# Router gate in the FFN phase: column-tiled gate product and a fold matmul for the logits

A Trainium2 kernel in raw Bass, reviewed for correctness before it was run.

## The reference

~~~python
import numpy as np
import jax
import jax.numpy as jnp
def _softmax(x, axis=-1):
    return jax.nn.softmax(x, axis=axis)
def _gelu(x):
    return jax.nn.gelu(x, approximate=True)
def _silu(x):
    return jax.nn.silu(x)
def _sigmoid(x):
    return jax.nn.sigmoid(x)
def _layernorm(x, axis=-1, eps=1e-05):
    m = jnp.mean(x, axis=axis, keepdims=True)
    v = jnp.var(x, axis=axis, keepdims=True)
    return (x - m) / jnp.sqrt(v + eps)
def _scatter_add(tgt, idx, src, axis=0):
    return tgt.at[idx].add(src)
def _segment_sum(src, seg, n):
    return jax.ops.segment_sum(src, seg, n)
kernel_name = 'mk_sandwich_d1_jaxref_r4_061a62'
def setup_inputs(seed: int=0):
    np.random.seed(seed)
    _w = jnp.asarray
    def _L0_attn_setup():
        import math
        import jax, jax.numpy as jnp
        import numpy as np
        def _alibi_slopes(n):
            def pow2_slopes(n):
                start = 2.0 ** (-2.0 ** (-(math.log2(n) - 3)))
                return [start * start ** i for i in range(n)]
            if math.log2(n).is_integer():
                return pow2_slopes(n)
            cp2 = 2 ** math.floor(math.log2(n))
            return pow2_slopes(cp2) + _alibi_slopes(2 * cp2)[0::2][:n - cp2]
        NUM_HEADS = 16
        key = jax.random.key(seed)
        ks = jax.random.split(key, 5)
        B, S, H = (2, 512, 512)
        return {'hidden_states': jax.random.normal(ks[0], (B, S, H), jnp.float32), 'w_qkv': jax.random.normal(ks[1], (H, 3 * H), jnp.float32) * H ** (-0.5), 'b_qkv': jax.random.normal(ks[2], (3 * H,), jnp.float32) * 0.02, 'w_proj': jax.random.normal(ks[3], (H, H), jnp.float32) * H ** (-0.5), 'b_proj': jax.random.normal(ks[4], (H,), jnp.float32) * 0.02}
    _L0_attn_in = _L0_attn_setup()
    def _L0_ffn_setup():
        import jax, jax.numpy as jnp
        import numpy as np
        BS, SLEN, DIM = (2, 512, 512)
        HIDDEN = 352
        E = 8
        TOP_K = 2
        ROUTE_SCALE = 1.0
        def _grouped_swiglu(xr, w1, w2, w3, group_sizes):
            xb = xr.astype(jnp.bfloat16)
            w1t = jnp.swapaxes(w1, 1, 2).astype(jnp.bfloat16)
            w3t = jnp.swapaxes(w3, 1, 2).astype(jnp.bfloat16)
            w2t = jnp.swapaxes(w2, 1, 2).astype(jnp.bfloat16)
            h = jax.nn.silu(jax.lax.ragged_dot(xb, w1t, group_sizes))
            h = h * jax.lax.ragged_dot(xb, w3t, group_sizes)
            return jax.lax.ragged_dot(h, w2t, group_sizes).astype(xr.dtype)
        key = jax.random.key(seed)
        ks = jax.random.split(key, 9)
        s = 0.02
        return {'x': jax.random.normal(ks[0], (BS, SLEN, DIM), jnp.float32), 'gate_w': jax.random.normal(ks[1], (E, DIM), jnp.float32) * s, 'w1': jax.random.normal(ks[2], (E, HIDDEN, DIM), jnp.float32) * s, 'w2': jax.random.normal(ks[3], (E, DIM, HIDDEN), jnp.float32) * s, 'w3': jax.random.normal(ks[4], (E, HIDDEN, DIM), jnp.float32) * s, 'sw1': jax.random.normal(ks[5], (HIDDEN, DIM), jnp.float32) * s, 'sw2': jax.random.normal(ks[6], (DIM, HIDDEN), jnp.float32) * s, 'sw3': jax.random.normal(ks[7], (HIDDEN, DIM), jnp.float32) * s, 'expert_bias': jnp.zeros((E,), jnp.float32)}
    _L0_ffn_in = _L0_ffn_setup()
    _d = {'L0_attn_hidden_states': _L0_attn_in['hidden_states'], 'L0_attn_w_qkv': _L0_attn_in['w_qkv'], 'L0_attn_b_qkv': _L0_attn_in['b_qkv'], 'L0_attn_w_proj': _L0_attn_in['w_proj'], 'L0_attn_b_proj': _L0_attn_in['b_proj'], 'L0_ffn_gate_w': _L0_ffn_in['gate_w'], 'L0_ffn_w1': _L0_ffn_in['w1'], 'L0_ffn_w2': _L0_ffn_in['w2'], 'L0_ffn_w3': _L0_ffn_in['w3'], 'L0_ffn_sw1': _L0_ffn_in['sw1'], 'L0_ffn_sw2': _L0_ffn_in['sw2'], 'L0_ffn_sw3': _L0_ffn_in['sw3'], 'L0_ffn_expert_bias': _L0_ffn_in['expert_bias']}
    _x0 = _d['L0_attn_hidden_states']
    _d['L0_attn_hidden_states'] = jax.random.normal(jax.random.fold_in(jax.random.key(seed), 1), (2, 1024, 512), dtype=_x0.dtype)
    del _x0
    return _d
def reference(L0_attn_hidden_states, L0_attn_w_qkv, L0_attn_b_qkv, L0_attn_w_proj, L0_attn_b_proj, L0_ffn_gate_w, L0_ffn_w1, L0_ffn_w2, L0_ffn_w3, L0_ffn_sw1, L0_ffn_sw2, L0_ffn_sw3, L0_ffn_expert_bias):
    def _L0_attn_ref(hidden_states, w_qkv, b_qkv, w_proj, b_proj):
        import math
        import jax, jax.numpy as jnp
        import numpy as np
        def _alibi_slopes(n):
            def pow2_slopes(n):
                start = 2.0 ** (-2.0 ** (-(math.log2(n) - 3)))
                return [start * start ** i for i in range(n)]
            if math.log2(n).is_integer():
                return pow2_slopes(n)
            cp2 = 2 ** math.floor(math.log2(n))
            return pow2_slopes(cp2) + _alibi_slopes(2 * cp2)[0::2][:n - cp2]
        NUM_HEADS = 16
        B, S, H = hidden_states.shape
        nh = NUM_HEADS
        hd = H // nh
        scale = 1.0 / hd
        qkv = hidden_states @ w_qkv + b_qkv
        q, k, v = jnp.split(qkv, 3, axis=-1)
        q = q.reshape(B, S, nh, hd)
        k = k.reshape(B, S, nh, hd)
        v = v.reshape(B, S, nh, hd)
        scores = jnp.einsum('bqhd,bkhd->bhqk', q, k) * scale
        slopes = jnp.asarray(_alibi_slopes(nh), dtype=scores.dtype)
        pos = jnp.arange(S)
        rel = (pos[None, :] - pos[:, None]).astype(scores.dtype)
        bias = slopes[:, None, None] * rel[None, :, :]
        causal = pos[None, :] <= pos[:, None]
        scores = jnp.where(causal[None, None], scores + bias[None], jnp.finfo(scores.dtype).min)
        attn = jax.nn.softmax(scores, axis=-1)
        out = jnp.einsum('bhqk,bkhd->bqhd', attn, v).reshape(B, S, H)
        return out @ w_proj + b_proj
    def _L0_ffn_ref(x, gate_w, w1, w2, w3, sw1, sw2, sw3, expert_bias):
        import jax, jax.numpy as jnp
        import numpy as np
        BS, SLEN, DIM = (2, 512, 512)
        HIDDEN = 352
        E = 8
        TOP_K = 2
        ROUTE_SCALE = 1.0
        def _grouped_swiglu(xr, w1, w2, w3, group_sizes):
            xb = xr.astype(jnp.bfloat16)
            w1t = jnp.swapaxes(w1, 1, 2).astype(jnp.bfloat16)
            w3t = jnp.swapaxes(w3, 1, 2).astype(jnp.bfloat16)
            w2t = jnp.swapaxes(w2, 1, 2).astype(jnp.bfloat16)
            h = jax.nn.silu(jax.lax.ragged_dot(xb, w1t, group_sizes))
            h = h * jax.lax.ragged_dot(xb, w3t, group_sizes)
            return jax.lax.ragged_dot(h, w2t, group_sizes).astype(xr.dtype)
        bs, slen, dim = x.shape
        xt = x.reshape(bs * slen, dim)
        scores = jax.nn.sigmoid((xt @ gate_w.T).astype(jnp.float32))
        _, sel = jax.lax.top_k(scores + expert_bias[None, :], TOP_K)
        top_scores = jnp.take_along_axis(scores, sel, axis=1) * ROUTE_SCALE
        sel_flat = sel.reshape(-1)
        num_tokens_per_expert = jnp.zeros((E,), jnp.int32).at[sel_flat].add(1)
        order = jnp.argsort(sel_flat, stable=True)
        scores_sorted = top_scores.reshape(-1)[order].astype(x.dtype)
        tok_idx = order // TOP_K
        routed_in = xt[tok_idx] * scores_sorted[:, None]
        routed_out = _grouped_swiglu(routed_in, w1, w2, w3, num_tokens_per_expert)
        shared = jax.nn.silu(xt @ sw1.T) * (xt @ sw3.T) @ sw2.T
        out = shared.at[tok_idx].add(routed_out)
        return out.reshape(bs, slen, dim)
    x = L0_attn_hidden_states
    x = x + _layernorm(_L0_attn_ref(_layernorm(x, axis=-1), L0_attn_w_qkv, L0_attn_b_qkv, L0_attn_w_proj, L0_attn_b_proj), axis=-1)
    x = x + _layernorm(_L0_ffn_ref(_layernorm(x, axis=-1), L0_ffn_gate_w, L0_ffn_w1, L0_ffn_w2, L0_ffn_w3, L0_ffn_sw1, L0_ffn_sw2, L0_ffn_sw3, L0_ffn_expert_bias), axis=-1)
    return x
_drawn_inputs = setup_inputs
def setup_inputs(seed=0):
    import zlib
    import numpy as np
    out = dict(_drawn_inputs(seed))
    spreads = {'L0_ffn_expert_bias': (0.0, 0.1)}
    factors = {}
    for name, (base, spread) in spreads.items():
        noise = np.random.default_rng([zlib.crc32(name.encode()), seed]).standard_normal(out[name].shape)
        drawn = base * np.exp(spread * noise) if base else spread * noise
        out[name] = jnp.asarray(drawn.astype(out[name].dtype))
    for name, factor in factors.items():
        out[name] = (out[name] * factor).astype(out[name].dtype)
    return out
~~~

## The kernel before

This version passed the check below.

Parts that the change does not touch are left out, as marked.

~~~python
import math
from contextlib import ExitStack
import numpy as np
import concourse.bass as bass
from concourse import mybir
F32 = mybir.dt.float32
F32R = mybir.dt.float32r
BF16 = mybir.dt.bfloat16
U32 = mybir.dt.uint32
ALU = mybir.AluOpType
ACT = mybir.ActivationFunctionType
P = 128
B, S, D = 2, 1024, 512
HEADS, HD = 16, 32
GROUPS = HEADS // 4
STEPS = B * GROUPS
DC = D // P
CH = 512
HALVES = S // CH
CHUNKS = B * HALVES
TT = CH // P
QT = S // P
HID = 352
MT = 3
MROWS = [128, 128, HID - 256]
E = 8
EPS = 1e-5
MASKED = -1e30
QMID = 256
# ... lines 30 to 64 left out
SCORE_UNITS = [(pair, qc, j) for pair in range(2) for qc in range(2) for j in range(4 * qc + 4)]
MAX_UNITS = [(h, i) for h in range(4) for k in range(QT // 2) for i in (QT - 1 - k, k)]
NS, NM = len(SCORE_UNITS), len(MAX_UNITS)
MAX_END = 0.79
# ... lines 69 to 80 left out
MAX_FROM = 12 - NM // DC
# ... lines 82 to 88 left out
MAX_AT = spread_maxima()
PROJ_AT = [6, 7, 9, 10]
ROOTS_AT = [17, 22]
MAX_BY = 1 + max(v for v in range(NS) if MAX_AT[v])
# ... lines 93 to 95 left out
GROUP_LAST = [max(v for v in range(NS) if group_of(v) == g) for g in range(4)]
GROUP_END = {v: g for g, v in enumerate(GROUP_LAST)}
FIRST = [("tr", 0), ("tr", 1), ("gate",), ("logits",)]
LAST_BODY = [("hidden", -1, 0), ("route",), ("hidden", -1, 1), ("scores",), ("hidden", -1, 2),
# ... lines 100 to 106 left out
BODY = list(LAST_BODY)
for _unit, _before in ((("proj", 0), ("hidden", 2, 0)), (("proj", 1), ("hidden", 3, 0)),
# ... lines 109 to 114 left out
    BODY.insert(BODY.index(_before), _unit)
BODY += [("gate",), ("logits",)]
TENANTS = ("tr", "gate", "logits", "hidden", "scores", "spread", "proj")
class Turns:
# ... lines 119 to 122 left out
    def slot(self, u):
        return self.units.index(u) % 2
    def bank(self, u):
        return 4 + 2 * self.slot(u)
    def used(self, u):
        return self.before + self.units.index(u) + 1
    def freed(self, u):
        return self.half(self.before) + self.units.index(u) // 2 + 1
    def half(self, n):
        return n // 2 if isinstance(n, int) else self.halved
    def with_half(self, halved):
        self.halved = halved
        return self
def units_in(plan):
    return len([u for u in plan if u[0] in TENANTS])
PRO_UNITS, BODY_UNITS = units_in(FIRST), units_in(BODY)
def first_turns():
    return Turns(FIRST, 0)
def body_turns(c, last):
    turns = Turns(LAST_BODY if last else BODY, PRO_UNITS + c * BODY_UNITS)
    return turns.with_half(PRO_UNITS // 2 + c * (BODY_UNITS // 2))
A_CHAIN = 3
NORM_AT = 3
C_CHAIN_FIRST = 6
C_CHAIN_PROLOGUE = 7
C_CHAIN_ROUTE = 6
C_CHAIN_FINAL = 3
def build(nc, x_in, wqkv, bqk, bv, wp, bp, gate, w1, w3, w2, sw1, sw3, sw2, eb,
          rel, pos, slp_in, ident_in, future_in, iota_in, out):
    ctx = ExitStack()
    with ctx:
        def sem(name):
            return ctx.enter_context(nc.semaphore(name))
        def place(stack, name, shape, dt):
            return stack.enter_context(nc.sbuf_tensor(name, shape, dt))
        qk_d = nc.dram_tensor("qk_split", (STEPS, 2, 2, P, S), F32, kind="Internal").ap()
        v_d = nc.dram_tensor("v_rows", (CHUNKS, CH, D), F32, kind="Internal").ap()
        att_d = nc.dram_tensor("attended", (CHUNKS, GROUPS, P, CH), F32, kind="Internal").ap()
        x1_d = nc.dram_tensor("after_attention", (CHUNKS, P, TT, D), F32, kind="Internal").ap()
        rec_d = nc.dram_tensor("one_over_sums", (STEPS, 4, S), F32, kind="Internal").ap()
        w13r = place(ctx, "w13r", [P, E, 2, DC, HID], BF16)
        w2r = place(ctx, "w2r", [P, E, MT, D], BF16)
        ident = place(ctx, "ident", [P, P], F32)
        identb = place(ctx, "identb", [P, P], BF16)
        future = place(ctx, "future", [P, P], BF16)
        pos_b = place(ctx, "pos_b", [P, 16], F32)
        slp = [place(ctx, f"slp{n}", [P, 4], F32) for n in range(2)]
        key_bias = [place(ctx, f"key_bias{n}", [P, 4, 8], F32) for n in range(2)]
        rowmax = place(ctx, "rowmax", [P, 4, QT], F32)
# ... lines 172 to 190 left out
        with ExitStack() as a:
# ... lines 192 to 200 left out
            v_st = [v_st0, place(a, "v_st1", [P, QT, P], F32)]
            ones = place(a, "ones", [P, HD], F32)
            probs = place(a, "probs", [P, 3, 2, CH], F32)
            raw = place(a, "raw", [P, 2, HALVES, CH], F32)
            sums = place(a, "sums", [P, HD], F32)
            recips = place(a, "recips", [P, HD], F32)
            place(a, "clear_of_b", [P, 7360], F32)
            alibi = [alibi0, place(a, "alibi1", [P, S], F32)]
        with ExitStack() as a:
            bp_c = place(a, "bp_c", [P, D], F32)
            x_c = place(a, "x_c", [P, TT, D], F32)
            y_c = place(a, "y_c", [P, TT, D], F32)
            s13_hi = place(a, "s13_hi", [P, 2, DC, HID], F32R)
            s13_lo = place(a, "s13_lo", [P, 2, DC, HID], F32R)
            st_c = place(a, "st_c", [P, TT, 6], F32)
            mv_c = place(a, "mv_c", [P, TT, 2], F32)
            var_c = place(a, "var_c", [P, TT], F32)
            std_c = place(a, "std_c", [P, TT], F32)
            rstd_c = place(a, "rstd_c", [P, TT], F32)
            xT = place(a, "xT", [P, DC, CH], F32)
            xT_hi = place(a, "xT_hi", [P, DC, CH], F32R)
            xT_lo = place(a, "xT_lo", [P, DC, CH], F32R)
            g_c = place(a, "g_c", [P, MT, CH], F32)
            s2_hi = place(a, "s2_hi", [P, MT, D], F32R)
            s2_lo = place(a, "s2_lo", [P, MT, D], F32R)
            logT_c = place(a, "logT_c", [E, CH], F32)
            scT_c = place(a, "scT_c", [HD + E, CH], F32R)
            gate_c = place(a, "gate_c", [P, DC, E], F32)
            eb_c = place(a, "eb_c", [P, E], F32)
            iota_c = place(a, "iota_c", [P, E], F32)
            sc_c = place(a, "sc_c", [P, TT, E], F32)
            scb_c = place(a, "scb_c", [P, TT, E], F32)
            top_c = place(a, "top_c", [P, TT, 8], F32)
            idx_c = place(a, "idx_c", [P, TT, 8], U32)
            idxf_c = place(a, "idxf_c", [P, TT, 8], F32)
            first_c = place(a, "first_c", [P, TT, E], F32)
            both_c = place(a, "both_c", [P, TT, E], F32)
            wsc_c = place(a, "wsc_c", [P, TT, E], F32)
            sel_c = place(a, "sel_c", [HD + E, E], F32R)
            silu = place(a, "silu", [P, 2, CH], F32)
            g_hi = place(a, "g_hi", [P, MT, CH], F32R)
            g_lo = place(a, "g_lo", [P, MT, CH], F32R)
            wp_c = place(a, "wp_c", [P, DC, D], F32)
            att_c = place(a, "att_c", [P, DC, CH], F32)
            rec_c = place(a, "rec_c", [P, 2, CH], F32)
            xs = place(a, "xs", [P, 2, DC, CH], BF16)
            gr = place(a, "gr", [P, 2, MT, CH], BF16)
        ps = ctx.enter_context(nc.psum_tensor("ps", [P, 8, 512], F32))
        wraw_third = [wraw[:, 0, :, :], wraw[:, 1, :, :], wraw_v[:, :, :]]
# ... lines 250 to 296 left out
        att_stored = [sem(f"att_stored{n}") for n in range(2)]
        c_w = sem("c_w")
        c_wp = sem("c_wp")
        c_sraw = [sem(f"c_sraw{n}") for n in range(3)]
# ... lines 301 to 321 left out
        c_use = sem("c_use")
        c_free = [sem(f"c_free{n}") for n in range(2)]
        c_wsc = sem("c_wsc")
        c_schi = sem("c_schi")
# ... lines 326 to 337 left out
        def _(sp):
            sp.dma_start(ident[:, :], ident_in).then_inc(ident_loaded, 16)
            wq = wqkv.rearrange("(d p) n -> p d n", p=P)
            x_chunks = x_in.rearrange("b (h t p) n -> (b h) p t n", h=HALVES, p=P)
# ... lines 342 to 359 left out
            sp.dma_start(pos_b[:, :], pos).then_inc(b_tab, 16)
            sp.dma_start(bqk_a[:, :], bqk).then_inc(biases_in, 16)
            sp.dma_start(bv_a[:, :], bv).then_inc(biases_in, 16)
            v_steps = v_d.rearrange("(b c) (j p) (g d) -> b g p (c j) d", b=B, p=P, d=P)
            def load_values(it, par, pair):
# ... lines 365 to 369 left out
            def load_pair(it, par, pair):
# ... lines 371 to 375 left out
                for t, dst, halves in ((0, q_st[par], (0, 1, 0)), (1, k_st[par], (0, 0, 1))):
                    for r, l in enumerate(halves):
                        sp.dma_start(dst[HD * r:HD * (r + 1), heads, :].bitcast(F32),
                                     qk_d[it, t, l, 64 * pair:64 * (pair + 1), :]
                                     .rearrange("(h d) n -> d h n", d=HD)).then_inc(b_in[par][pair], 16)
                if not (isinstance(it, int) and it == 0):
                    load_values(it, par, pair)
# ... lines 383 to 389 left out
            def store_pair(it, pair):
# ... lines 391 to 393 left out
                for e in range(2):
                    row = 64 * pair + HD * e
                    sp.dma_start(sums[row:row + HD, :],
                                 raw[64 + HD * e:65 + HD * e, pair, :, :]
                                 .rearrange("p c (m n) -> p (c m) n", n=HD)).then_inc(sums_moved, 16)
                sp.dma_start(att_by_step(it)[64 * pair:64 * (pair + 1)], raw[0:64, pair, :, :]
                             ).then_inc(att_stored[pair], 16)
            def store_recips(it):
                sp.wait_ge(b_rec, it + 1)
                sp.dma_start(rec_d[it].rearrange("h (m n) -> (h m) n", n=HD), recips[:, :]
                             ).then_inc(sums_moved, 16)
            def att_by_step(it):
                return att_d.rearrange("(b c) g p n -> b g p c n", c=HALVES)[it // GROUPS, it % GROUPS]
            def sp_step(it, par, more=True, invert=True):
                if more:
                    load_pair(it + 1, 1 - par, 0)
# ... lines 410 to 428 left out
            load_slopes(1, 1)
            store_a(CHUNKS - 1, True)
            store_rows(0, 0)
            sp.wait_ge(a_mm, 12 * CHUNKS)
# ... lines 433 to 446 left out
            def load_rec(c, r):
                for h in range(4):
                    sp.dma_start(rec_c[HD * h:HD * (h + 1), :, :],
                                 rec_chunks[c // HALVES, c % HALVES, 2 * r:2 * r + 2, h, :]
                                 .partition_broadcast(HD)
                                 ).then_inc(c_rec, 16)
            def load_att(c):
                sp.dma_start(att_c[:, :, :], att_d[c].rearrange("g p n -> p g n")).then_inc(c_att, 16)
            for n in range(2):
                sp.wait_ge(att_stored[n], 16 * GROUPS)
            sp.wait_ge(sums_moved, 16 * 5 * GROUPS)
            load_att(0)
            load_rec(0, 0)
            sp.dma_start(wp_c[:, :, :], wp.rearrange("(d p) n -> p d n", p=P)).then_inc(c_wp, 16)
            sp_step(STEPS - 1, 1, more=False, invert=False)
            sp.wait_ge(c_mul, 2)
            load_rec(0, 1)
            store_recips(STEPS - 2)
            sp.wait_ge(b_pv, (STEPS - 1) * NS)
            sp.wait_ge(b_max, STEPS * NM)
            sp.wait_ge(b_rows, 32 * STEPS)
            sp.dma_start(bp_c[:, :], bp).then_inc(c_wp, 16)
            sp.dma_start(x_c[:, :, :], x_chunks[0]).then_inc(c_x, 16)
            sp.dma_start(xs_raw, sw1.rearrange("(d p) n -> p d n", p=P)).then_inc(c_sraw[0], 16)
            sp.dma_start(gr_raw, sw3.rearrange("(d p) n -> p d n", p=P)).then_inc(c_sraw[1], 16)
            store_pair(STEPS - 1, 0)
            store_pair(STEPS - 1, 1)
            sp.wait_ge(b_pv, STEPS * NS)
            sp.dma_start(g_c[:, :, :], sw2.rearrange("m p n -> p m n")).then_inc(c_sraw[2], 16)
            sp.dma_start(gate_c[:, :, :], gate).then_inc(c_w, 16)
            sp.dma_start(eb_c[:, :], eb).then_inc(c_w, 16)
            sp.dma_start(iota_c[:, :], iota_in).then_inc(c_w, 16)
            store_recips(STEPS - 1)
            sp.wait_ge(c_x1, 1)
            sp.dma_start(x1_d[0], x_c[:, :, :]).then_inc(c_stored, 16)
            with sp.Fori(0, CHUNKS - 1) as c:
                sp.wait_ge(x_free, 1 + c)
                sp.wait_ge(c_stored, 16 * (1 + 2 * c))
                sp.dma_start(x_c[:, :, :], x_chunks[c + 1]).then_inc(c_x, 16)
                sp.wait_ge(c_proj, c + 1)
                load_att(c + 1)
                sp.wait_ge(c_mul, GROUPS * (c + 1))
                load_rec(c + 1, 0)
                sp.wait_ge(c_mul, GROUPS * (c + 1) + 2)
                load_rec(c + 1, 1)
                sp.wait_ge(c_x1, c + 2)
                sp.dma_start(x1_d[c + 1], x_c[:, :, :]).then_inc(c_stored, 16)
                sp.wait_ge(c_stored, 16 * (2 + 2 * c))
                sp.wait_ge(c_xn, c + 2)
                sp.dma_start(x_c[:, :, :], x1_d[c]).then_inc(c_x1in, 16)
                sp.wait_ge(c_out, c + 1)
                sp.dma_start(out_chunks[c], y_c[:, :, :]).then_inc(c_stored, 16)
# ... lines 499 to 504 left out
        def _(pool):
            pool.dma_start(future[:, :], future_in).then_inc(mask_in, 16)
            pool.wait_ge(wraw_in[2], 16)
            for e in range(E):
                pool.dma_start(w13r[:, e, 0, :, :], w1[e].rearrange("(d p) n -> p d n", p=P)
                               ).then_inc(routed_in, 16)
                pool.dma_start(w13r[:, e, 1, :, :], w3[e].rearrange("(d p) n -> p d n", p=P)
                               ).then_inc(routed_in, 16)
                pool.dma_start(w2r[:, e, :, :], w2[e].rearrange("m p n -> p m n")
                               ).then_inc(routed_in, 16)
            pool.wait_ge(b_tab, 32)
# ... lines 516 to 586 left out
        def _(act):
            def split_w(third):
                act.wait_ge(wraw_in[third], 16)
                act.copy(wqkv_hi[:, :, third * D:(third + 1) * D], wraw_third[third]
                         ).then_inc(w_hi_done, 1)
            def root_a(c):
                act.wait_ge(a_var, c + 1)
                act.activation(std_a[:, :], var_a[:, :], ACT.Sqrt).then_inc(a_std, 1)
            def high_a(c):
                for d in range(DC):
                    act.wait_ge(a_tr, c * DC + d + 1)
                    if d == 0 and not (isinstance(c, int) and c == 0):
                        act.wait_ge(a_mm, c * 12)
                    act.copy(xT_hi_a[:, d, :], ps[:, d, :]).then_inc(a_xhi, 1)
            act.wait_ge(ident_loaded, 16)
            act.copy(identb[:, :], ident[:, :]).then_inc(consts_b, 1)
            root_a(0)
            split_w(0)
# ... lines 605 to 621 left out
            with act.Fori(0, CHUNKS - 1) as c:
                act_a(c, False)
            act_a(CHUNKS - 1, True)
            def exps(it, par, v):
                pair, qc, j = SCORE_UNITS[v]
# ... lines 627 to 630 left out
                for e in range(2):
# ... lines 632 to 634 left out
                    act.activation(probs[:, v % 3, e, 0:width], ps[:, score_bank(v, e), 0:width], ACT.Exp,
                                   bias=key_bias[par][:, 2 * pair + e, j - 4 * qc + 4:j - 4 * qc + 5],
                                   scale=1.0 / HD).then_inc(b_exp, 1)
            def shift_rows(it):
                act.wait_ge(b_shT, it + 1)
                if not (isinstance(it, int) and it == 0):
                    act.wait_ge(b_rows, 32 * it)
                act.copy(shift_hi[:, :], ps[0:4 * QT, 0, 0:P]).then_inc(b_shhi, 1)
            def root(n):
                act.wait_ge(c_var, n)
                act.activation(std_c[:, :], var_c[:, :], ACT.Sqrt).then_inc(c_std, 1)
            def copy_out(it, g):
                act.wait_ge(b_pv, it * NS + GROUP_LAST[g] + 1)
                if g % 2 == 0 and not (isinstance(it, int) and it == 0):
                    act.wait_ge(att_stored[g // 2], 16 * it)
                    if g == 0:
                        act.wait_ge(sums_moved, 16 * (5 * it - 1))
                act.copy(raw[:, g // 2, g % 2, :], ps[:, 6 + g % 2, :]).then_inc(b_raw, 1)
            def act_step(it, par, maxima=True):
                for v in range(NS):
                    for n, at in enumerate(ROOTS_AT):
# ... lines 656 to 670 left out
                act_step(2 * n + 1, 1)
            act_step(STEPS, 0, maxima=False)
            act.wait_ge(b_pv, STEPS * NS)
            act.copy(sel_c[0:HD, :], ident[0:HD, 0:E]).then_inc(c_sel, 1)
            act.copy(sel_c[HD:HD + E, :], ident[HD:HD + E, HD:HD + E]).then_inc(c_sel, 1)
            def act_units(w, c, nxt, roots):
                for u in w.plan:
                    if u[0] == "root":
                        root(roots + 1 + u[1])
                    if u[0] not in ("tr", "gate", "logits", "hidden", "scores"):
                        continue
                    slot, bank = w.slot(u), w.bank(u)
                    if u == ("tr", 0) and c is not None:
                        act.wait_ge(c_free[w.slot(("spread", E - 1))], w.freed(("spread", E - 1)))
                    if u[0] != "hidden":
                        act.wait_ge(c_use, w.used(u))
                    if u[0] == "tr":
                        for d in range(2 * u[1], 2 * u[1] + 2):
                            act.copy(xT_hi[:, d, :], ps[:, bank + d % 2, :]).then_inc(c_xhi, 1)
                            act.copy(xT[:, d, :], ps[:, bank + d % 2, :]).then_inc(c_xT, 1)
                    elif u[0] == "gate":
                        act.copy(logT_c[:, :], ps[0:E, bank, :]).then_inc(c_free[slot], 1)
                    elif u[0] == "logits":
                        act.activation(sc_c[:, :, :],
                                       ps[:, bank, 0:TT * E].rearrange("p (t e) -> p t e", e=E),
                                       ACT.Sigmoid).then_inc(c_free[slot], 1)
                    elif u[0] == "scores":
                        act.copy(scT_c[0:E, :], ps[0:E, bank, :]).then_inc(c_schi, 1)
                    else:
                        _, e, m = u
                        r = MROWS[m]
                        t = (e + 1) * MT + m
                        act.wait_ge(c_first, c * MT * (E + 1) + t + 1)
                        if t >= 2:
                            prev = ("hidden", (t - 2) // MT - 1, (t - 2) % MT)
                            act.wait_ge(c_free[w.slot(prev)], w.freed(prev))
                        act.activation(silu[0:r, t % 2, :], ps[0:r, bank, :], ACT.Silu
                                       ).then_inc(c_silu, 1)
                    if u == ("hidden", -1, MT - 1):
                        for m in range(MT):
                            prev = ("hidden", -1, m)
                            act.wait_ge(c_free[w.slot(prev)], w.freed(prev))
                            act.copy(g_hi[0:MROWS[m], m, :], g_c[0:MROWS[m], m, :]).then_inc(c_ghi, 1)
            act_units(first_turns(), None, 0, None)
            act.wait_ge(c_sraw[2], 16)
            act.copy(s2_hi[:, :, :], g_c[:, :, :]).then_inc(c_shi, 1)
            act.wait_ge(c_sel, 3)
            for n in range(2):
                act.wait_ge(att_stored[n], 16 * STEPS)
            act.wait_ge(sums_moved, 16 * 5 * STEPS)
            with act.Fori(0, CHUNKS - 1) as c:
                act_units(body_turns(c, False), c, c + 1, 2 + 3 * c)
                root(5 + 3 * c)
            act_units(body_turns(CHUNKS - 1, True), CHUNKS - 1, None, None)
            root(3 * CHUNKS)
        @block.vector
        def _(dve):
# ... lines 728 to 859 left out
            def proj_out(w, u, nxt, stored):
# ... lines 861 to 864 left out
                for t in tiles:
                    last = dve.tensor_tensor(y_c[:, t, :], ps[:, w.bank(u) + t % 2, :], bp_c[:, :],
                                             ALU.add)
                last.then_inc(c_free[slot], 1)
                wait_alone(dve, c_free[slot], w.freed(u))
                for t in tiles:
                    last = dve.bn_stats(st_c[:, t, :], y_c[:, t, :])
# ... lines 872 to 917 left out
            def route(w, c):
                dve.wait_ge(c_free[1], w.half(w.before))
                for t in range(TT):
                    last = dve.tensor_tensor(scb_c[:, t, :], sc_c[:, t, :], eb_c[:, :], ALU.add)
# ... lines 922 to 942 left out
            def dve_units(w, c, nxt, roots, stored):
                for u in w.plan:
# ... lines 945 to 948 left out
                    elif u[0] == "route":
                        route(w, c)
                    elif u[0] in ("gate", "logits", "down", "root"):
                        continue
                    elif u[0] == "tr":
                        for d in range(2 * u[1], 2 * u[1] + 2):
                            dve.wait_ge(c_xT, nxt * DC + d + 1)
                            last = dve.tensor_tensor(xT_lo[:, d, :], ps[:, w.bank(u) + d % 2, :],
                                                     xT_hi[:, d, :], ALU.subtract)
                        last.then_inc(c_free[w.slot(u)], 1)
                    elif u[0] == "scores":
                        dve.wait_ge(c_schi, c + 1)
                        dve.tensor_tensor(scT_c[HD:HD + E, :], ps[0:E, w.bank(u), :], scT_c[0:E, :],
                                          ALU.subtract).then_inc(c_free[w.slot(u)], 1)
                    elif u[0] == "spread":
                        e = u[1]
# ... lines 965 to 967 left out
                        for d in range(DC):
                            last = dve.tensor_tensor(xs[:, e % 2, d, :], xT[:, d, :],
                                                     ps[:, w.bank(u), :], ALU.mult)
                        last.then_inc(c_free[w.slot(u)], 1)
                    else:
                        _, e, m = u
# ... lines 974 to 979 left out
                        else:
                            dst = gr[0:r, e % 2, m, :]
                            if m == 0 and e >= 2:
                                dve.wait_ge(c_down, c * (E + 1) + e)
                        dve.tensor_tensor(dst, silu[0:r, t % 2, :], ps[0:r, w.bank(u) + 1, :],
                                          ALU.mult).then_inc(c_free[w.slot(u)], 1)
            def final(c, roots):
                dve.wait_ge(c_down, (c + 1) * (E + 1))
                for t in range(TT):
                    last = dve.bn_stats(st_c[:, t, :], ps[:, t, :])
                cc.post(last)
                gathered()
                inverted(roots + 1)
                for t in range(TT):
                    last = normed(t, y_c[:, t, :], ps[:, t, :])
                last.then_inc(c_y, 1)
            per_body = C_CHAIN_PROLOGUE + C_CHAIN_ROUTE + C_CHAIN_FINAL
            dve_units(first_turns(), None, 0, None, None)
            invert_sums(STEPS - 1)
            split_low(2)
            dve.wait_ge(c_slo, 3)
            dve.wait_ge(c_w, 48)
            with dve.Fori(0, CHUNKS - 1) as c:
                cc.start(C_CHAIN_FIRST + c * per_body)
                dve_units(body_turns(c, False), c, c + 1, 2 + 3 * c, 16 * (1 + 2 * c))
                final(c, 4 + 3 * c)
                assert cc.n == per_body, cc.n
            cc.start(C_CHAIN_FIRST + (CHUNKS - 1) * per_body)
            dve_units(body_turns(CHUNKS - 1, True), CHUNKS - 1, None, None, None)
            dve.wait_ge(c_stored, 16 * (2 * CHUNKS - 1))
            final(CHUNKS - 1, 3 * CHUNKS - 1)
            dve.wait_ge(c_y, CHUNKS)
            dve.wait_ge(c_x1in, 16 * CHUNKS)
            for t in range(TT):
                last = dve.tensor_tensor(y_c[:, t, :], y_c[:, t, :], x_c[:, t, :], ALU.add)
            last.then_inc(c_out, 1)
        @block.tensor
        def _(pe):
            def split_product(dst, terms, start=True, stop=True):
                for n, (lhsT, rhs) in enumerate(terms):
                    last = pe.matmul(dst, lhsT, rhs, start=start and n == 0,
                                     stop=stop and n == len(terms) - 1)
                return last
            def max_scores(it, u, par):
# ... lines 1024 to 1029 left out
                for c in range(0, width, 512):
                    w = min(512, width - c)
                    last = pe.matmul(ps[:, max_bank(u) + c // 512, 0:w],
                                     q_st[par][0:96, h, i * P:(i + 1) * P],
                                     k_st[par][0:96, h, c:c + w], start=True, stop=True)
                last.then_inc(b_s1, 1)
            def transposes_a(c):
                pe.wait_ge(a_xn, c + 1)
                for d in range(DC):
                    for t in range(TT):
                        last = pe.transpose(ps[:, d, t * P:(t + 1) * P],
                                            xn_a[:, t, d * P:(d + 1) * P], ident[:, :])
                    last.then_inc(a_tr, 1)
            def pe_a(c, first, last):
# ... lines 1044 to 1073 left out
            transposes_a(0)
            pe_a(0, True, False)
            with pe.Fori(1, CHUNKS - 1) as c:
                pe_a(c, False, False)
            pe_a(CHUNKS - 1, False, True)
            pe.wait_ge(a_ev, 12 * CHUNKS)
            pe.wait_ge(consts_b, 1)
            pe.wait_ge(mask_in, 16)
            def scores_of(it, v, par):
# ... lines 1083 to 1085 left out
                for e in range(2):
# ... lines 1087 to 1089 left out
                    last = pe.matmul(ps[:, score_bank(v, e), 0:width], k_st[par][0:98, h, j * P:(j + 1) * P],
                                     q_st[par][0:98, h, q0:q0 + width], start=True, stop=P * j != q0)
                    if P * j == q0:
                        last = pe.matmul(ps[:, score_bank(v, e), 0:P], identb[:, :], future[:, :],
                                         start=False, stop=True)
                    last.then_inc(b_st, 1)
            def values_of(it, v, par):
# ... lines 1097 to 1102 left out
                for e in range(2):
                    pe.wait_ge(b_exp, (it * NS + v) * 2 + e + 1)
                    h = 2 * pair + e
                    for row, lhsT in ((HD * e, v_st[par][:, j, HD * h:HD * (h + 1)]),
                                      (64 + HD * e, ones[:, :])):
                        last = pe.matmul(ps[row:row + HD, 6 + g % 2, q0 - CH * qc:CH], lhsT,
                                         probs[:, v % 3, e, 0:width], start=j == 0,
                                         stop=j == 4 * qc + 3, tile_position=(0, row))
# ... lines 1111 to 1126 left out
            def transpose_shifts(it):
                pe.wait_ge(b_shift, it + 1)
                pe.transpose(ps[0:4 * QT, 0, 0:P], shift[:, :, :].rearrange("p h i -> p (h i)"),
                             ident[:, :]).then_inc(b_shT, 1)
            def pe_step(it, par, n, maxima=True):
                if isinstance(it, int) and it == 1:
                    pe.wait_ge(b_init, 1)
# ... lines 1134 to 1161 left out
            def down(w, c, e, tiles=range(MT)):
# ... lines 1163 to 1165 left out
                for m in tiles:
# ... lines 1167 to 1169 left out
                    else:
                        u = ("hidden", e, m)
                        pe.wait_ge(c_free[w.slot(u)], w.freed(u))
                    for t in range(TT):
                        tok = slice(t * P, (t + 1) * P)
# ... lines 1175 to 1185 left out
            def pe_units(w, c, nxt):
                for u in w.plan:
                    if u[0] == "down":
                        down(w, c, *u[1:])
                    if u[0] not in TENANTS:
                        continue
                    bank, slot = w.bank(u), w.slot(u)
                    n = w.units.index(u)
                    if not (c is None and n < 2):
                        pe.wait_ge(c_free[slot], w.freed(u) - 1)
                    if u[0] == "proj":
                        pe.wait_ge(c_mul, GROUPS * (nxt + 1))
                        for t in range(2 * u[1], 2 * u[1] + 2):
                            for g in range(GROUPS):
                                last = pe.matmul(ps[:, bank + t % 2, :], att_c[:, g, t * P:(t + 1) * P],
                                                 wp_c[:, g, :], start=g == 0, stop=g == GROUPS - 1)
                    elif u[0] == "tr":
                        pe.wait_ge(c_xn, nxt + 1)
                        for d in range(2 * u[1], 2 * u[1] + 2):
                            for t in range(TT):
                                last = pe.transpose(ps[:, bank + d % 2, t * P:(t + 1) * P],
                                                    y_c[:, t, d * P:(d + 1) * P], ident[:, :])
                    elif u[0] == "gate":
                        pe.wait_ge(c_xT, (nxt + 1) * DC)
                        pe.wait_ge(c_w, 48)
                        for d in range(DC):
                            last = pe.matmul(ps[0:E, bank, :], gate_c[:, d, :], xT[:, d, :],
                                             start=d == 0, stop=d == DC - 1)
                    elif u[0] == "logits":
                        v = ("gate",)
                        wait_alone(pe, c_free[w.slot(v)], w.freed(v))
                        for t in range(TT):
                            last = pe.transpose(ps[:, bank, t * E:(t + 1) * E],
                                                logT_c[:, t * P:(t + 1) * P], ident[0:E, 0:E])
                    elif u[0] == "scores":
                        pe.wait_ge(c_wsc, c + 1)
                        for t in range(TT):
                            last = pe.transpose(ps[0:E, bank, t * P:(t + 1) * P], wsc_c[:, t, :],
                                                ident[:, :])
                    elif u[0] == "spread":
                        v = ("scores",)
                        pe.wait_ge(c_free[w.slot(v)], w.freed(v))
                        last = pe.matmul(ps[:, bank, :], sel_c[:, u[1]:u[1] + 1].to_broadcast([HD + E, P]),
                                         scT_c[:, :], start=True, stop=True)
                    else:
                        _, e, m = u
                        r = MROWS[m]
                        if e < 0:
                            pe.wait_ge(c_free[1], w.half(w.before) - 1)
                        elif m == 0:
                            v = ("spread", e)
                            pe.wait_ge(c_free[w.slot(v)], w.freed(v))
                            if e == 0:
                                pe.wait_ge(routed_in, 16 * 3 * E)
                        for k in range(2):
                            terms = []
                            for d in range(DC):
# ... lines 1243 to 1246 left out
                                else:
                                    terms += [(w13r[:, e, k, d, m * P:m * P + r],
                                               xs[:, e % 2, d, :])]
                            last = split_product(ps[0:r, bank + k, :], terms)
                            if k == 0:
                                last.then_inc(c_first, 1)
# ... lines 1253 to 1259 left out
            with pe.Fori(0, CHUNKS - 1) as c:
                pe_units(body_turns(c, False), c, c + 1)
            pe_units(body_turns(CHUNKS - 1, True), CHUNKS - 1, None)
def kernel(**inputs):
    import concourse.bacc as _bacc
    from concourse.bass_utils import run_bass_kernel_spmd as _run
    get = {k: np.asarray(v) for k, v in inputs.items()}
    pad = MT * P - HID
    def columns(w):
        return np.ascontiguousarray(np.swapaxes(w, -1, -2))
    def rows_padded(w):
        w = columns(w)
        w = np.pad(w, [(0, 0)] * (w.ndim - 2) + [(0, pad), (0, 0)])
        return w.reshape(*w.shape[:-2], MT, P, D)
    b_qkv = get["L0_attn_b_qkv"]
    arrays = {
        "x": get["L0_attn_hidden_states"],
        "wqkv": get["L0_attn_w_qkv"],
        "bqk": columns(b_qkv[:2 * D].reshape(8, P)),
        "bv": np.broadcast_to(b_qkv[2 * D:], (P, D)),
        "wp": get["L0_attn_w_proj"],
        "bp": np.broadcast_to(get["L0_attn_b_proj"], (P, D)),
        "gate": columns(get["L0_ffn_gate_w"]).reshape(DC, P, E).transpose(1, 0, 2),
        "w1": columns(get["L0_ffn_w1"]),
        "w3": columns(get["L0_ffn_w3"]),
        "w2": rows_padded(get["L0_ffn_w2"]),
        "sw1": columns(get["L0_ffn_sw1"]),
        "sw3": columns(get["L0_ffn_sw3"]),
        "sw2": rows_padded(get["L0_ffn_sw2"]),
        "eb": np.broadcast_to(get["L0_ffn_expert_bias"], (P, E)),
        **constants(),
    }
    arrays = {k: np.ascontiguousarray(v) for k, v in arrays.items()}
    nc = _bacc.Bacc("TRN2", target_bir_lowering=False, num_devices=1)
    args = [nc.dram_tensor(f"in_{k}", v.shape, mybir.dt.from_np(v.dtype), kind="ExternalInput").ap()
            for k, v in arrays.items()]
    args.append(nc.dram_tensor("y", (B, S, D), F32, kind="ExternalOutput").ap())
    build(nc, *args)
    arrays = {f"in_{k}": v for k, v in arrays.items()}
    return _run(nc, [arrays], core_ids=[0]).results[0]["y"]
~~~

## The change

The gate product used eight columns of the PE array and ran four accumulating fp32 matmuls one after another. The new code pads each gate slice to 32 columns and gives each of the four contraction chunks its own column tile, so the four matmuls can overlap and each leaves a partial sum in its own 32-partition quadrant. The former transpose of the logits becomes a matmul against a stacked identity, `fold_c`, which transposes and adds the four partials in one instruction. Buffers, host arrays and the load semaphore are enlarged to match.

~~~diff
--- before.py
+++ after.py
@@ -146,9 +146,9 @@
 C_CHAIN_FIRST = 6
 C_CHAIN_PROLOGUE = 7
 C_CHAIN_ROUTE = 6
 C_CHAIN_FINAL = 3
-def build(nc, x_in, wqkv, bqk, bv, wp, bp, gate, w1, w3, w2, sw1, sw3, sw2, eb,
+def build(nc, x_in, wqkv, bqk, bv, wp, bp, gate, fold, w1, w3, w2, sw1, sw3, sw2, eb,
           rel, pos, slp_in, ident_in, future_in, iota_in, out):
     ctx = ExitStack()
     with ctx:
         def sem(name):
@@ -222,11 +222,12 @@
             xT_lo = place(a, "xT_lo", [P, DC, CH], F32R)
             g_c = place(a, "g_c", [P, MT, CH], F32)
             s2_hi = place(a, "s2_hi", [P, MT, D], F32R)
             s2_lo = place(a, "s2_lo", [P, MT, D], F32R)
-            logT_c = place(a, "logT_c", [E, CH], F32)
+            logT_c = place(a, "logT_c", [P, CH], F32)
             scT_c = place(a, "scT_c", [HD + E, CH], F32R)
-            gate_c = place(a, "gate_c", [P, DC, E], F32)
+            gate_c = place(a, "gate_c", [P, DC, HD], F32)
+            fold_c = place(a, "fold_c", [P, E], F32)
             eb_c = place(a, "eb_c", [P, E], F32)
             iota_c = place(a, "iota_c", [P, E], F32)
             sc_c = place(a, "sc_c", [P, TT, E], F32)
             scb_c = place(a, "scb_c", [P, TT, E], F32)
@@ -473,8 +474,9 @@
             store_pair(STEPS - 1, 1)
             sp.wait_ge(b_pv, STEPS * NS)
             sp.dma_start(g_c[:, :, :], sw2.rearrange("m p n -> p m n")).then_inc(c_sraw[2], 16)
             sp.dma_start(gate_c[:, :, :], gate).then_inc(c_w, 16)
+            sp.dma_start(fold_c[:, :], fold).then_inc(c_w, 16)
             sp.dma_start(eb_c[:, :], eb).then_inc(c_w, 16)
             sp.dma_start(iota_c[:, :], iota_in).then_inc(c_w, 16)
             store_recips(STEPS - 1)
             sp.wait_ge(c_x1, 1)
@@ -688,9 +690,9 @@
                         for d in range(2 * u[1], 2 * u[1] + 2):
                             act.copy(xT_hi[:, d, :], ps[:, bank + d % 2, :]).then_inc(c_xhi, 1)
                             act.copy(xT[:, d, :], ps[:, bank + d % 2, :]).then_inc(c_xT, 1)
                     elif u[0] == "gate":
-                        act.copy(logT_c[:, :], ps[0:E, bank, :]).then_inc(c_free[slot], 1)
+                        act.copy(logT_c[:, :], ps[:, bank, :]).then_inc(c_free[slot], 1)
                     elif u[0] == "logits":
                         act.activation(sc_c[:, :, :],
                                        ps[:, bank, 0:TT * E].rearrange("p (t e) -> p t e", e=E),
                                        ACT.Sigmoid).then_inc(c_free[slot], 1)
@@ -997,9 +999,9 @@
             dve_units(first_turns(), None, 0, None, None)
             invert_sums(STEPS - 1)
             split_low(2)
             dve.wait_ge(c_slo, 3)
-            dve.wait_ge(c_w, 48)
+            dve.wait_ge(c_w, 64)
             with dve.Fori(0, CHUNKS - 1) as c:
                 cc.start(C_CHAIN_FIRST + c * per_body)
                 dve_units(body_turns(c, False), c, c + 1, 2 + 3 * c, 16 * (1 + 2 * c))
                 final(c, 4 + 3 * c)
@@ -1206,18 +1208,20 @@
                                 last = pe.transpose(ps[:, bank + d % 2, t * P:(t + 1) * P],
                                                     y_c[:, t, d * P:(d + 1) * P], ident[:, :])
                     elif u[0] == "gate":
                         pe.wait_ge(c_xT, (nxt + 1) * DC)
-                        pe.wait_ge(c_w, 48)
+                        pe.wait_ge(c_w, 64)
                         for d in range(DC):
-                            last = pe.matmul(ps[0:E, bank, :], gate_c[:, d, :], xT[:, d, :],
-                                             start=d == 0, stop=d == DC - 1)
+                            last = pe.matmul(ps[HD * d:HD * (d + 1), bank, :], gate_c[:, d, :],
+                                             xT[:, d, :], start=True, stop=True,
+                                             tile_position=(0, HD * d))
                     elif u[0] == "logits":
                         v = ("gate",)
                         wait_alone(pe, c_free[w.slot(v)], w.freed(v))
                         for t in range(TT):
-                            last = pe.transpose(ps[:, bank, t * E:(t + 1) * E],
-                                                logT_c[:, t * P:(t + 1) * P], ident[0:E, 0:E])
+                            last = pe.matmul(ps[:, bank, t * E:(t + 1) * E],
+                                             logT_c[:, t * P:(t + 1) * P], fold_c[:, :],
+                                             start=True, stop=True)
                     elif u[0] == "scores":
                         pe.wait_ge(c_wsc, c + 1)
                         for t in range(TT):
                             last = pe.transpose(ps[0:E, bank, t * P:(t + 1) * P], wsc_c[:, t, :],
@@ -1278,9 +1282,11 @@
         "bqk": columns(b_qkv[:2 * D].reshape(8, P)),
         "bv": np.broadcast_to(b_qkv[2 * D:], (P, D)),
         "wp": get["L0_attn_w_proj"],
         "bp": np.broadcast_to(get["L0_attn_b_proj"], (P, D)),
-        "gate": columns(get["L0_ffn_gate_w"]).reshape(DC, P, E).transpose(1, 0, 2),
+        "gate": np.pad(columns(get["L0_ffn_gate_w"]).reshape(DC, P, E).transpose(1, 0, 2),
+                       [(0, 0), (0, 0), (0, HD - E)]),
+        "fold": np.tile(np.eye(HD, E, dtype=np.float32), (P // HD, 1)),
         "w1": columns(get["L0_ffn_w1"]),
         "w3": columns(get["L0_ffn_w3"]),
         "w2": rows_padded(get["L0_ffn_w2"]),
         "sw1": columns(get["L0_ffn_sw1"]),
~~~

## The check

The check is the build for the chip, then a run in the instruction-level simulator with its race detector on. The run must end, and the outputs must be finite and agree with the reference within bounds. The ways it can end:

A. it passes
B. a data race: two accesses to the same memory (SBUF, PSUM or DRAM) that nothing orders, a PSUM bank conflict among them
C. a semaphore race: a wait that different increments can meet, or an increment or clear that is not ordered with a wait and can change what the wait sees
D. deadlock or hang: instructions wait on each other for ever, whether the build finds the cycle, the simulator stops, or the run times out
E. NaN or inf turns up in an output or on the way
F. wrong values: finite, but they differ from the reference by more than the check allows
G. a read of memory that was never written or still holds another tile's data, or an access out of bounds
H. the build refuses the kernel: no space, an operand or instruction that the hardware rules do not allow, or a check of the builder such as low-precision accumulation
I. the chip stops the program with an error

## The review, before the run

**SBUF placement (least trusted).** `gate_c` grows from 128 to 512 bytes per partition and `fold_c` adds 32. `logT_c` does not grow, because fewer partitions already reserve the same bytes. Everything from `eb_c` to `gr` therefore moves up 416 bytes.

- Space: the visible lifelong tensors take about 71,136 bytes and the last phase took about 140,688. The new total is about 212,240. The Trainium skill's SBUF page leaves about 208 KiB after the descriptor scratch. About 600 bytes remain for padding and unseen lifelong tensors.
- The shift tensors (about 1.1 KB) would break this if they were lifelong. `shift_hi` and `shift_lo` lie in the attention stack.
- Early loads against `alibi1`: `rec_c` now ends near offset 126,770. The attention tensors before `clear_of_b` sum to at least 98,688, so `alibi1` starts at 128,128 or later.
- Small tensors against `raw`: `sel_c` is written after `b_pv` completes, while `raw` may still be draining. It now ends near 89,900, and `raw` starts at 90,240 or later. The small buffers stay over `probs`, which is dead by then.
- `silu` and `g_hi` may overlap `raw`, but ACT waits for `att_stored` and `sums_moved` before the bodies write them.
- `xs` and `gr` may overlap `alibi1`, but their early loads wait for `b_max`.

**Column tiles.** Each matmul writes `ps[HD * d:HD * (d + 1), bank, :]` with `tile_position=(0, HD * d)`, K=128, M=32, fp32. `values_of` already issues fp32 matmuls at rows 0, 32, 64 and 96 of one bank. The skill's PSUM page clears written-bits per bank and written quadrant, so four `start=True` matmuls in four quadrants do not disturb one another.

**Uninitialised reads.** ACT now copies `ps[:, bank, :]`. The four matmuls write all 128 partitions and all 512 columns. Padded gate columns are zero, so rows 8 to 31 of each quadrant hold zeros.

**Fold algebra.** `np.tile(np.eye(HD, E), (4, 1))` is [128, 8] with a one at row 32d+e, column e. `logT_c[:, tok].T @ fold_c` is therefore the sum over d of the partial for expert e, with tokens on partitions, the layout the sigmoid reads.

**Packed logits groups.** Four `start=True` matmuls share one bank in disjoint eight-column slices. A later start clears bits but not data, and no slice accumulates again.

**Semaphores.** Four DMAs add 16 each to `c_w`. Both visible waits became 64, so each takes the full total and no partial count can pass. All four loads are issued before `store_recips(STEPS - 1)`, so the gate's wait forms no cycle with `invert_sums`. PE passes `c_w` in the gate unit before it reads `fold_c`. The units, `c_use` and `c_free` counts, and slots are unchanged over the prologue and all four bodies.

**Reuse in flight.** PE reads `logT_c` only after `wait_alone` on the gate's `c_free`. The next ACT copy waits for a later PE `c_use`, which follows the old logits matmuls in PE order. The gate takes its bank after the previous tenant is freed. The extra quadrants belong to the same slot, and earlier tenants such as `tr` already used them.

**Host side.** The dictionary order `gate`, `fold`, `w1` matches the signature. The padded gate is [128, 4, 32] fp32 and matches its tile.

**Numerics.** Products with 1.0 and zeros add nothing, and only the order of a fp32 sum changes. A flipped top-2 choice would need a gap near 1e-7, which is very unlikely over 2,048 tokens.

Chances: A 84%, B 4%, C 1%, D 1%, E 1%, F 3%, G 1%, H 4%, I 1%.

Forecast: A

## The result

The version passed the check. It also gave the right result on a Trainium2 chip.

## Which parts matter

Each of these was run through the same check:

- the change without its part at lines 477 to 692 (from `sp.dma_start(eb_c[:, :], eb).then_inc(c_w, 16)`) of the kernel before: was refused by the build ("AssertionError: tensor_copy partition size mismatch: AP[0] has 128 partitions, AP[1] has 8 partitions /   line 1302, in kernel: build(nc, *args) /   line 587, in build: @block.scalar")
- the change without its part at lines 1001 to 1001 (from `dve.wait_ge(c_w, 48)`) of the kernel before: passed the check
- the change without its part at lines 1210 to 1213 (from `pe.wait_ge(c_w, 48)`) of the kernel before: was refused by the build ("AssertionError: matmul output partition dimension mismatch: expected 32 (lhsT free dimension), but got 8 /   line 1302, in kernel: build(nc, *args) /   line 1018, in build: @block.tensor")

## Why

The change holds because the four partials never share a quadrant, every byte the wider copy reads is written first, and the new load is counted where it is consumed. No run above was refused for a fault in values or ordering, so most of this rests on reading the code, with the full pass as confirmation.

**Four starts in one bank.** Each gate matmul writes `ps[HD * d:HD * (d + 1), bank, :]` with `start=True, stop=True` and `tile_position=(0, HD * d)`. The PSUM page of the Trainium skill says that a start clears written-bits over one bank and only the quadrants written. The starts at rows 0, 32, 64 and 96 therefore cannot touch one another.

Keeping the old `start=d == 0` would have broken this. In the prologue the gate is unit 2, slot 0, bank 4. Unit `("tr", 0)` had filled all 128 partitions of that bank with fp32 transposes. The matmuls for d = 1 to 3 would then add to those transposes in the last 128 columns, whose bits were still set, and on a chip the logits would be wrong. Not run.

**The wider copy.** `act.copy(logT_c[:, :], ps[:, bank, :])` reads 128 partitions. Padding `gate_c` to `HD` columns makes four matmuls of 32 rows cover exactly those partitions, and the padded rows come out as zero.

Two runs show that the shapes hang together. With the copy's part left out, the build stopped at "AP[0] has 128 partitions, AP[1] has 8 partitions". With the gate matmul's part left out, it stopped at "expected 32 (lhsT free dimension), but got 8". Both are shape refusals and say nothing of ordering or values.

**The fold.** `np.tile(np.eye(HD, E, dtype=np.float32), (P // HD, 1))` has a one at row 32d + e, column e. The matmul with `logT_c` as the stationary operand therefore sums the four partials of expert e and puts tokens on partitions. That is the layout the sigmoid read before. A fold with ones in one quadrant only would keep one contraction chunk of four, giving finite but wrong logits. Not run.

**The load count.** `ident`-style constants aside, four DMAs now add 16 each to `c_w`, 64 in all, once for the whole kernel. PE waits for 64 in the gate unit, before its first read of `gate_c` and, later in its own order, of `fold_c`. A PE wait left at 48 could pass with one or more of the four loads not fully landed. That wait was not run alone, since its part also carried the matmul.

**The Vector wait is not what holds it.** With `dve.wait_ge(c_w, 48)` left unchanged, the check still passed. The code offers a reason for the order of the reads in `route`. Before `route` reads `eb_c` it executes `dve.wait_ge(c_free[1], w.half(w.before))`. In the first body `w.before` is 4, so it waits for 2, which `("tr", 1)` and `("logits",)` supply. The logits increment comes from ACT after PE's logits, and PE has by then passed `c_w` at 64.

**`logT_c` in flight.** PE waits on the gate's `c_free` through `wait_alone` before reading it. ACT's next gate copy waits on `c_use` for a later gate, which PE issues after the earlier logits.

**Space.** The enlarged `gate_c` and the new `fold_c` add 384 + 32 = 416 bytes per partition. The build accepted the layout and the race detector accepted the shifted overlaps.

The evidence does not settle how much room is left, which shifted neighbours came closest, or whether the column tiles gained any time.

## On a chip

The version also gave the right result on a Trainium2 chip, so the main question a simulator pass leaves open is answered for that run. The TensorE page of the Trainium skill describes column tiles at 32-partition outputs running concurrently, which supports the pattern. Nothing shown gives timing, repeated runs, or the exactness of an fp32 matmul by 1.0 where a transpose stood before.

## The review in hindsight

The forecast was right. The deciding step was the column-tile check: four `start=True` matmuls in four quadrants, which `values_of` already does at the same rows when `j == 0`, together with the finding that "The four matmuls write all 128 partitions and all 512 columns."

One step was right but did not ask whether each wait is needed. The review said of both `c_w` waits that "each takes the full total and no partial count can pass". The run with the Vector wait left at 48 also passed. The visible line `dve.wait_ge(c_free[1], w.half(w.before))` in `route` shows that the reads there are backed up by PE's wait through the logits.

The placement arithmetic, named as least trusted, depended on tensors not visible above. The build's acceptance settled the space and the run under the race detector the overlaps, rather than the estimates of where `raw` and `alibi1` begin.

## What to carry to other kernels

When an accumulating matmul is split into column tiles of one bank, check that each tile starts its own group, that the tiles lie in different 32-partition quadrants, and that together they write every partition the next reader copies. When a load joins a shared semaphore, raise the wait of each engine that reads the data. A kernel with a wait left at the old count can still pass the check where another chain of semaphores already orders that wait behind all the loads, so find that chain before calling the wait needed or spare.
